# A change to a kernel

A Trainium2 kernel in raw Bass. Each change is traced through the code before it is run; then its result is given, and at the end why.

## The inputs

The reference program's inputs, by name, type and shape:

~~~text
x: float32 [4, 512, 256]
ctx_1024: float32 [4, 1024, 256]
L0_xattn_cos: float32 [1024, 32]
L0_xattn_sin: float32 [1024, 32]
L0_xattn_ln_lat_g: float32 [256]
L0_xattn_ln_lat_b: float32 [256]
L0_xattn_ln_ctx_g: float32 [256]
L0_xattn_ln_ctx_b: float32 [256]
L0_xattn_Wq: float32 [256, 1024]
L0_xattn_Wkv: float32 [256, 2048]
L0_xattn_Wo: float32 [1024, 256]
L0_xattn_bo: float32 [256]
L0_ffn_router_w: float32 [8, 256]
L0_ffn_router_b: float32 [8]
L0_ffn_expert_w: float32 [8, 256, 256]
L0_ffn_expert_b: float32 [8, 256]
L1_xattn_Wq: float32 [256, 16, 64]
L1_xattn_bq: float32 [16, 64]
L1_xattn_Wk: float32 [256, 16, 64]
L1_xattn_bk: float32 [16, 64]
L1_xattn_Wv: float32 [256, 16, 64]
L1_xattn_bv: float32 [16, 64]
L1_xattn_Wo: float32 [16, 64, 256]
L1_xattn_bo: float32 [256]
L1_ffn_Wq: float32 [256, 512]
L1_ffn_Wk: float32 [256, 512]
L1_ffn_Ws: float32 [256, 40]
L1_ffn_Wd: float32 [256, 40]
L1_ffn_Wv: float32 [5, 256, 64]
L1_ffn_Wo: float32 [5, 64, 256]
~~~

## The kernel

This version passes the check below. Parts that the changes do not touch are left out, as marked.

~~~python
from contextlib import ExitStack
from dataclasses import dataclass
from math import exp
import concourse.bass as bass
from concourse import mybir
P = 128
D = 256
NQ = 512
QT = NQ // P
DH = 64
EPS = 1e-5
CLIP = 11.0
# ... lines 13 to 16 left out
class Links:
    X: object
# ... lines 19 to 27 left out
def take_moments(nc, dve, tiles, sems, src, n, base):
    stats, mv, varr, _, _, carrier = tiles
    norm_steps, var_ready, _ = sems
    for t in range(n):
        nc.vector.bn_stats(stats[:, t, :], src(t)).then_inc(norm_steps, 1)
    dve.wait_ge(norm_steps, base + n)
    nc.vector.memset(carrier[:, :], 0.0)
    for t in range(n):
# ... lines 36 to 42 stand in the diff
    for of, k in [("x", 0), ("x", 1), ("c", 0)] if latent else [("x", 0)]:
        tiles = range(0, QT if of == "x" else KT, 2)
        out += [("stat", b, of, k, t) for t in tiles] + [("aggr", b, of, k), ("newton", b, of, k)]
        out += [("rows", b, of, k, t) for t in tiles]
    return out
def context_plan(latent, B, NP, KT):
    steps, parts = B * NP, KT // 2
    front, between, mid, tail, late = ([[] for _ in range(steps * parts)] for _ in range(5))
    def put(where, s, d, *items):
        where[s * parts + d] += items
    def turn(b, of, ch, g=0):
        return ("turn", b, of, ch, g)
    for s in range(steps):
        b, p = divmod(s, NP)
        more = s + 1 < steps
        if latent and s > 0:
            put(late, s, 0, ("norm", s - 1))
        if p == 0 and b:
            for t, d in enumerate((1, 2, 3, 3) if latent else (2, 2, 3, 3)):
                put(late, s, d, ("out", b - 1, t))
            put(late, s, 3, ("store", b - 1))
# ... lines 64 to 67 left out
        if p == 0 and b + 1 < B:
# ... lines 69 to 98 left out
        if s == 0:
            put(tail, s, 0, ("V", 0, 0), ("V", 0, 1), ("K", 1, 1), ("fold",))
            put(tail, s, 1, ("V", 0, 2), ("V", 0, 3))
        group, half = divmod(s + 2, 2)
        if group < steps // 2:
            if group * 2 // NP == b:
                for i in range(2):
                    put(tail, s, 2 * i, ("V", group, 2 * half + i))
            elif half == 1:
                for t in range(parts):
                    put(tail, s, t, ("V", group, t))
        entering = p == NP - 2 and b + 1 < B
        if entering:
            n = b + 1
            put(tail, s, 0, turn(n, "c", 0, 0), ("sum", s - 1))
            put(tail, s, 1, ("norm", s - 1), turn(n, "c", 1, 0), turn(n, "c", 0, 1))
            put(tail, s, 2, ("K", s + 2, 0), turn(n, "c", 1, 1), turn(n, "x", 0))
            put(tail, s, 3, turn(n, "x", 1), ("K", s + 2, 1), ("shift", s + 1), ("q", s + 2))
            continue
        if s > 0:
            put(tail, s, 0, ("sum", s - 1))
            put(tail, s, 1, ("norm", s - 1))
        if s + 2 < steps:
            put(tail, s, 1, ("K", s + 2, 0))
            put(tail, s, 2, ("q", s + 2))
            put(tail, s, 3, ("K", s + 2, 1))
# ... lines 125 to 130 stand in the diff
        for k, item in enumerate(items):
            late[first + k * room // len(items)].insert(0, item)
    first = norm_items(latent, 0, KT)
    turns = [turn(0, "x", ch) for ch in range(2)], [turn(0, "c", ch, g) for g in range(KT // 4) for ch in range(2)]
    if latent:
        plan = [("load", 0), ("wload", 0), ("wload", 1)] + first + [("wsplit", 0), ("wsplit", 1)] + turns[0] + turns[1]
        plan += [("q", 0)] + [("kv", 0, t) for t in range(2)] + [("kT", 0, 0), ("kv", 0, 2), ("kv", 0, 3)]
    else:
        at = first.index(("newton", 0, "x", 0))
        plan = [("constants",)] + first[:at] + [("wsplit", 0), ("wsplit", 1), ("wload", 2), ("wload", 3)] + turns[1][:2]
        plan += first[at:] + turns[1][2:] + [("K", 0, 0), ("K", 0, 1)] + turns[0] + [("q", 0), ("wsplit", 2), ("wsplit", 3)]
        maxima = [("max", 0, qt, i, h) for i in range(KT // 4) for qt in range(QT) for h in range(2)]
        plan += maxima[:6] + [("K", 1, 0)] + maxima[6:12] + [("q", 1)] + maxima[12:] + [("shift", 0)]
    for n in range(steps * parts):
        s, d = divmod(n, parts)
        scores = [("S", s, 2 * d), *between[n], ("S", s, 2 * d + 1)]
        behind = [("AV", *divmod(s * KT + 2 * d - 2 + i, KT)) for i in range(2)] if n else []
        if d == 0 and s:
            behind.append(("evac", s - 1))
        clips = [("clip", s, 2 * d + i) for i in range(2)] if latent else []
        adds = [("add", s, 2 * d + i) for i in range(2)]
        if d == 0 and not latent:
            plan += behind + front[n] + scores + mid[n]
        else:
            plan += front[n] + scores + mid[n] + behind
# ... lines 156 to 162 stand in the diff
        while plan[behind][0] != "norm" and units < BANKS - 1:
            units += plan[behind][0] in RING
            behind += 1
        plan.insert(behind, ("guess", item[1]))
    return plan
def context_layer(nc, name, latent, x_in, x_out, context, weights, B, NP, KT, links):
# ... lines 169 to 172 left out
    HEAD = (slice(0, DH), slice(DH, P))
# ... lines 174 to 179 left out
    lone = None if latent else B * NP - 1
    plan = context_plan(latent, B, NP, KT)
    SPLIT = ("q", "kT", "K") if latent else ("turn", "q", "K")
    units = [item for item in plan if item[0] in RING]
    unit = {item: n for n, item in enumerate(units)}
    split = {item: n + 1 for n, item in enumerate(i for i in plan if i[0] in SPLIT)}
    turning = {item: n + 1 for n, item in enumerate(i for i in plan if i[0] == "turn")}
    rounds = {item: n + 1 for n, item in enumerate(i for i in plan if i[0] == "aggr")}
    norm_steps_after, rows_before, n, done = {}, {}, 0, 0
    for item in plan:
        if item[0] in ("stat", "aggr", "newton"):
# ... lines 191 to 197 left out
    with ctx:
        def sb(label, shape, dt=fp32):
            return ctx.enter_context(nc.sbuf_tensor(f"{name}_{label}", shape, dt))
        def sem(label):
            return ctx.enter_context(nc.semaphore(f"{name}_{label}"))
        X, XN, C, WRAW = links.X, links.XN, links.C, links.WRAW
# ... lines 204 to 213 left out
        VN = [sb(f"VN{i}", [P, KT, VW]) for i in range(2)]
        OT, WO, bo = sb("OT", [P, NP, NQ]), sb("WO", [P, NP, D]), sb("bo", [P, D])
# ... lines 216 to 231 left out
        scores = [ctx.enter_context(nc.psum_tensor(f"{name}_scores{i}", [P, 2, NQ], fp32)) for i in range(2)]
        outT = ctx.enter_context(nc.psum_tensor(f"{name}_outT", [P, NQ], fp32))
        ring = [ctx.enter_context(nc.psum_tensor(f"{name}_ring{i}", [P, 512], fp32)) for i in range(BANKS)]
# ... lines 235 to 237 left out
        wo_loaded, evacuated = sem("wo_loaded"), sem("evacuated")
        norm_steps, var_ready, rsqrt_ready = sem("norm_steps"), sem("var_ready"), sem("rsqrt_ready")
        rows_ready = sem("rows_ready")
        w_high, w_split = sem("w_high"), sem("w_split")
        full, free = sem("full"), [sem(f"free{i}") for i in range(BANKS)]
        high, turn_low = sem("high"), sem("turn_low")
        v_copied, rotated, k_turned = sem("v_copied"), sem("rotated"), sem("k_turned")
# ... lines 245 to 250 stand in the diff
        p_ready = clipped if latent else exp_done
        CONSTANTS = 6 if latent else 3
        MADE, EARLY = 4, 3
        def bank_of(item):
            return ring[unit[item] % BANKS]
        def freed(item):
            return free[unit[item] % BANKS], unit[item] // BANKS + 1
        def tile_no(s, t):
            return s * KT + t
        def adds_until(t, mine):
            return max(mine.index(t), 1)
        block = ctx.enter_context(nc.Block())
        @block.sync
        def _(sp):
            def constant(dst, src, columns=False):
                sp.dma_start(dst, src, allow_slow_non_contiguous=columns).then_inc(const_loaded, 16)
            def constants():
# ... lines 268 to 276 left out
                sp.dma_start(WO[:, :, :], weights["Wo"].rearrange("(c p) n -> p c n", p=P)).then_inc(wo_loaded, 16)
                sp.dma_start(bo[:, :], weights["bo"].rearrange("(a n) -> a n", a=1).broadcast_to([P, D])).then_inc(wo_loaded, 16)
            for item in plan:
# ... lines 280 to 302 left out
                elif kind == "ahead":
                    sp.wait_ge(full, last_turn[B - 1] + 1)
                    sp.wait_ge(x_stored, 16)
                    links.ahead(sp)
                elif kind == "xload":
                    b = item[1]
                    if b:
                        sp.wait_ge(x_stored, 16 * b)
                    elif links.before:
                        sp.wait_ge(links.before, 16 * B)
# ... lines 313 to 320 stand in the diff
            nc.gpsimd.memset(ident[:, :], 0.0).then_inc(const_set, 1)
            pool.wait_ge(const_set, 1)
            nc.gpsimd.affine_select(out=ident[:, :], in_=ident[:, :], compare_op=ALU.not_equal, fill=1.0, base=0,
                                    pattern=[[-1, P]], channel_multiplier=1).then_inc(const_made, 1)
# ... lines 325 to 328 left out
            for item in plan:
# ... lines 330 to 335 left out
                elif kind == "wsplit":
                    p = item[1]
                    cols = slice(p * P, (p + 1) * P)
# ... lines 339 to 344 left out
                elif kind == "fold":
                    pool.wait_ge(const_loaded, 16 * CONSTANTS)
                    pool.wait_ge(const_made, MADE)
                    nc.gpsimd.tensor_tensor(OT[:, 0:2, :].rearrange("p c (q m) -> p (c q) m", m=P),
                                            bqkv[:, 2, :].unsqueeze(2).broadcast_to([P, NP, P]),
                                            ones[:, 0:1].unsqueeze(1).broadcast_to([P, NP, P]), ALU.mult).then_inc(biased, 1)
                elif kind == "xload":
                    b = item[1]
                    pool.wait_ge(x_loaded, 16 * (b + 1))
                    pool.wait_ge(wo_loaded, 32)
                    if not latent:
                        pool.wait_ge(*freed(("fold",)))
                    nc.gpsimd.tensor_tensor(X[:, :, :], X[:, :, :], bo[:, :].unsqueeze(1).broadcast_to([P, QT, D]), ALU.add)\
                      .then_inc(biased, 1)
# ... lines 359 to 361 left out
                elif kind == "kv":
                    _, s, t = item
                    n = s * (KT // 2) + t
                    pool.wait_ge(*freed(item))
                    nc.gpsimd.tensor_tensor(KR[:, 2 * t:2 * t + 2, :], rot1s[n % 2][:, :, :], rot2s[n % 2][:, :, :], ALU.add)\
                      .then_inc(rotated, 1)
                elif kind == "add" and item[1] != lone and item[2] in BY_POOL[1:]:
# ... lines 369 to 372 left out
                    if j == 1:
                        if s:
                            pool.wait_ge(full, unit["sum", s - 1] + 1)
# ... lines 376 to 381 left out
                elif kind == "norm" and not latent:
# ... lines 383 to 388 left out
                    nc.gpsimd.tensor_tensor(OT[:, p, :], OT[:, p, :], newt[:, :], ALU.mult).then_inc(normed, 1)
        @block.scalar
        def _(act):
# ... lines 392 to 395 left out
            for item in plan:
# ... lines 397 to 451 left out
                elif kind == "kv":
                    _, s, t = item
                    if s >= 2 and t == 0:
                        act.wait_ge(av_done, tile_no(s - 1, 0))
                    src = bank[:, :].rearrange("p (s n) -> p s n", s=2)
                    nc.scalar.activation(VN[s % 2][:, 2 * t:2 * t + 2, :], src[:, :, 128:256], ACT.Copy).then_inc(v_copied, 1)
                elif kind == "V":
                    _, group, t = item
                    if group >= 2 and t == 0:
                        act.wait_ge(av_done, tile_no(2 * group - 2, 0))
# ... lines 462 to 480 left out
                elif kind == "evac":
                    s = item[1]
                    b, p = divmod(s, NP)
                    act.wait_ge(av_done, tile_no(s + 1, 0))
                    if b and p == 0:
                        act.wait_ge(full, unit["out", b - 1, QT - 1] + 1)
                    if s == 0 and not latent:
                        act.wait_ge(*freed(("fold",)))
                    nc.scalar.activation(OT[:, p, :], outT[:, :], ACT.Copy).then_inc(evacuated, 1)
                elif kind == "sum":
                    s = item[1]
                    if s:
                        act.wait_ge(normed, s)
# ... lines 494 to 496 left out
                elif kind == "norm" and not latent:
                    s = item[1]
                    act.wait_ge(*freed(("sum", s)))
                    nc.scalar.activation(newt[:, :], newt[:, :], ACT.Copy, scale=-1.0, bias=2.0).then_inc(corrected, 1)
        @block.vector
        def _(dve):
            for item in plan:
# ... lines 504 to 517 left out
                elif kind == "aggr":
# ... lines 519 to 525 left out
                    nc.vector.tensor_scalar(varr[:, 0:n], mv[:, 0:n, 1], EPS, None, ALU.add).then_inc(var_ready, 1)
# ... lines 527 to 542 left out
                elif kind == "turn":
# ... lines 544 to 546 left out
                    if latent:
                        dve.wait_ge(*freed(item))
# ... lines 549 to 554 left out
                elif kind == "fold":
                    dve.wait_ge(full, unit[item] + 1)
                    nc.vector.tensor_tensor(bo[:, :], bank[:, 0:D], bo[:, :], ALU.add).then_inc(taken, 1)
# ... lines 558 to 569 left out
                elif kind == "kv":
# ... lines 571 to 574 left out
                    K = bank[:, :].rearrange("p (s n) -> p s n", s=2)[:, :, 0:128]
# ... lines 576 to 589 left out
                elif kind == "max":
                    _, s, qt, i, h = item
                    dve.wait_ge(full, unit[item] + 1)
                    nc.vector.reduce_max(part[:, qt, h, i:i + 1], bank[:, :], AX.X).then_inc(taken, 1)
                    if (qt, i, h) == (QT - 1, KT // 4 - 1, 1):
                        for behind in (("max", s, qt - 1, i, 1), ("max", s, qt, i, 0), item):
                            dve.wait_ge(*freed(behind))
                        nc.vector.reduce_max(top[:, :, :], part[:, :, :, :], AX.X).then_inc(max_steps, 1)
# ... lines 598 to 606 left out
                elif kind == "add" and item[2] in BY_DVE[1:]:
# ... lines 608 to 611 left out
                    if j == 1:
                        if s:
                            dve.wait_ge(full, unit["sum", s - 1] + 1)
# ... lines 615 to 620 left out
                elif kind == "add" and item[1] == lone and item[2]:
# ... lines 622 to 624 left out
                    if t == 1:
                        dve.wait_ge(full, unit["sum", s - 1] + 1)
# ... lines 627 to 629 left out
                    nc.vector.tensor_tensor(acc_pool[:, :, :], first[:, :, :], probs[g % PROBS][:, :, :], ALU.add)\
                      .then_inc(dve_added, 1)
                elif kind == "guess":
                    s = item[1]
                    total = ring[unit["sum", s] % BANKS]
                    dve.wait_ge(guessed, s + 1)
                    if s and not latent:
                        dve.wait_ge(normed, s)
                    nc.vector.tensor_tensor(newt[:, :], total[:, :], guess[:, :], ALU.mult).then_inc(free[unit["sum", s] % BANKS], 1)
                elif kind == "norm" and latent:
                    s = item[1]
                    b, p = divmod(s, NP)
                    dve.wait_ge(*freed(("sum", s)))
                    nc.vector.scalar_tensor_tensor(out=newt[:, :], in0=newt[:, :], scalar=-2.0, in1=guess[:, :],
                                                   op0=ALU.add, op1=ALU.mult).then_inc(newt_steps, 1)
                    dve.wait_ge(newt_steps, s + 1)
                    dve.wait_ge(evacuated, s + 1)
                    nc.vector.scalar_tensor_tensor(out=OT[:, p, :], in0=OT[:, p, :], scalar=-1.0, in1=newt[:, :],
                                                   op0=ALU.mult, op1=ALU.mult).then_inc(normed, 1)
                elif kind == "out":
                    _, b, t = item
# ... lines 651 to 656 stand in the diff
            def product(out, passes):
                for i, (still, moving) in enumerate(passes):
                    last = nc.tensor.matmul(out, still, moving, start=i == 0, stop=i == len(passes) - 1)
                return last
            def three(highs, lows, highs2, lows2):
                return [pair for a, al, w, wl in zip(highs, lows, highs2, lows2) for pair in ((a, w), (a, wl), (al, w))]
            def turned(item):
                if latent:
                    pe.wait_ge(turn_low, turning[item])
                else:
                    pe.wait_ge(*freed(item))
            for item in plan:
                kind = item[0]
                if kind in RING:
                    bank = bank_of(item)
                    if unit[item] >= BANKS:
                        pe.wait_ge(free[unit[item] % BANKS], unit[item] // BANKS)
                if kind == "turn":
# ... lines 675 to 684 left out
                elif kind == "fold":
                    pe.wait_ge(biased, 1)
                    pe.wait_ge(wo_loaded, 32)
                    product(bank[:, 0:D], [(OT[:, p // 4, p % 4 * P:p % 4 * P + P], WO[:, p, :]) for p in range(NP)]).then_inc(full, 1)
# ... lines 689 to 704 left out
                elif kind in ("kv", "V"):
# ... lines 706 to 715 left out
                    for k in range(2):
                        ts = slice((2 * t + k) * P, (2 * t + k + 1) * P)
# ... lines 718 to 727 left out
                elif kind == "max":
                    _, s, qt, i, h = item
                    if (qt, h) == (0, 0):
                        pe.wait_ge(*freed(("q", s)))
                        pe.wait_ge(*freed(("K", s, i)))
# ... lines 733 to 742 left out
                elif kind == "S":
# ... lines 744 to 747 left out
                    if t == 0:
                        pe.wait_ge(*freed(("q", s)))
                        if not latent:
                            pe.wait_ge(*freed(("K", s, 0)))
                            pe.wait_ge(*freed(("K", s, 1)))
                            pe.wait_ge(*freed(("shift", s)))
                    if latent and t % 4 == 0:
                        pe.wait_ge(*freed(("kT", s, t // 4)))
# ... lines 756 to 768 left out
                elif kind == "AV":
                    _, s, t = item
                    g = tile_no(s, t)
                    pe.wait_ge(p_ready, g + 1)
                    if latent:
                        pe.wait_ge(v_copied, s * (KT // 2) + t // 2 + 1)
                        V, at = VN[s % 2], 0
                    else:
                        pe.wait_ge(*freed(("V", s // 2, t // 2)))
                        V, at = VN[s // 2 % 2], s % 2 * P
                    if t == 0 and s:
                        pe.wait_ge(evacuated, s)
                    for h in range(2):
                        last = nc.tensor.matmul(outT[HEAD[h], :], V[:, t, at + h * DH:at + (h + 1) * DH],
                                                probs[g % PROBS][:, h, :], start=t == 0, stop=t == KT - 1)
                    last.then_inc(av_done, 1)
                elif kind == "sum":
# ... lines 786 to 790 left out
                    elif BY_POOL:
                        pe.wait_ge(pool_added, (s + 1) * POOL_ADDS)
                    accs = [acc_dve] * bool(BY_DVE) + [acc_pool] * bool(BY_POOL)
                    for acc in accs:
                        for h in range(2):
# ... lines 796 to 801 stand in the diff
                    if t == 0:
                        pe.wait_ge(normed, (b + 1) * NP)
                        pe.wait_ge(wo_loaded, 32)
                    product(bank[:, 0:D], [(OT[:, c, ts], WO[:, c, :]) for c in range(NP)]).then_inc(full, 1)
SELF_RING = ("turn", "gate", "q", "K", "max", "shift", "sum", "back", "mixT", "out")
def self_plan(B, NP, KT):
    steps, parts = B * NP, 4
    front, before, tail, late = ([[] for _ in range(steps * parts)] for _ in range(4))
    def put(where, s, d, *items):
        where[s * parts + d] += items
    for s in range(steps):
        b, p = divmod(s, NP)
        more = b + 1 < B
        if s + 1 < steps:
# ... lines 816 to 820 left out
        if s + 2 < steps:
            put(tail, s, 0, ("K", s + 2))
            put(tail, s, 2, ("q", s + 2))
        if s:
            front[s * parts].insert(0, ("recip", s - 1))
            put(tail, s, 1, ("back", s - 1))
            put(late, s, 2, ("mask", s - 1, 1), ("mask", s - 1, 0))
# ... lines 828 to 857 left out
        for k, item in enumerate(items):
            late[first + k * parts // len(items)].append(item)
    plan = [("wload",), ("gload",)] + norm_items(False, 0, KT)
# ... lines 861 to 871 left out
    last = steps - 1
# ... lines 873 to 876 left out
def self_layer(nc, name, x_in, x_out, weights, B, NP, KT, links):
# ... lines 878 to 887 left out
    plan = self_plan(B, NP, KT)
# ... lines 889 to 894 left out
    for item in plan:
        if item[0] in ("stat", "aggr", "newton", "rows"):
            n += {"stat": 2, "aggr": QT, "newton": 4, "rows": 2}[item[0]]
            norm_steps_after[item] = n
    steps = B * NP
# ... lines 900 to 906 left out
    with ctx:
        def sb(label, shape, dt=fp32):
            return ctx.enter_context(nc.sbuf_tensor(f"{name}_{label}", shape, dt))
        def sem(label):
            return ctx.enter_context(nc.semaphore(f"{name}_{label}"))
        X, XN = links.X, links.XN
        XTH, XTL = ([sb(f"XT{part}{i}", [P, 2, NQ], f32r) for i in range(2)] for part in "HL")
        WRAW, GRAW = sb("WRAW", [P, 2, 2, INNER]), sb("GRAW", [P, 2, NGATE])
# ... lines 915 to 921 left out
        VN = [sb(f"VN{i}", [P, QT, 2, DH]) for i in range(2)]
        v_part = sb("v_part", [P, QT, 2, DH])
        OT = [sb(f"OT{i}", [P, NQ]) for i in range(2)]
# ... lines 925 to 927 left out
        mixedT, WO = sb("mixedT", [P, 3, NQ]), sb("WO", [P, 3, D])
# ... lines 929 to 939 left out
        scores = [ctx.enter_context(nc.psum_tensor(f"{name}_scores{i}", [P, 2, NQ], fp32)) for i in range(2)]
        outT = ctx.enter_context(nc.psum_tensor(f"{name}_outT", [P, NQ], fp32))
        ring = [ctx.enter_context(nc.psum_tensor(f"{name}_ring{i}", [P, 512], fp32)) for i in range(BANKS)]
        rows_loaded, x_stored = links.rows_loaded, links.stored
        x_loaded, w_loaded, g_loaded, wo_loaded = (sem(n) for n in ("x_loaded", "w_loaded", "g_loaded", "wo_loaded"))
# ... lines 945 to 947 left out
        full, free = sem("full"), [sem(f"free{i}") for i in range(BANKS)]
# ... lines 949 to 952 left out
        rows_masked, rows_gated = sem("rows_masked"), sem("rows_gated")
        gate_exp, gate_steps, v_steps = sem("gate_exp"), sem("gate_steps"), sem("v_steps")
        mix_steps, ident_rounded = sem("mix_steps"), sem("ident_rounded")
        MADE = 7
        def bank_of(item):
            return ring[unit[item] % BANKS]
        def freed(item):
            return free[unit[item] % BANKS], unit[item] // BANKS + 1
        def tile_no(s, t):
            return s * KT + t
        block = ctx.enter_context(nc.Block())
        @block.sync
        def _(sp):
            for item in plan:
                kind = item[0]
                if kind == "load":
                    b = item[1]
                    sp.wait_ge(full, unit["turn", b - 1, "x", 1, 0] + 1)
# ... lines 971 to 976 left out
                elif kind == "gload":
# ... lines 978 to 985 left out
                    sp.dma_start(WO[:, 0:2, :], weights["Wo"][0:256, :].rearrange("(c p) n -> p c n", p=P)).then_inc(wo_loaded, 16)
                    sp.dma_start(WO[0:64, 2, :], weights["Wo"][256:320, :]).then_inc(wo_loaded, 16)
                elif kind == "xload":
# ... lines 989 to 991 left out
                    else:
                        sp.wait_ge(links.before, 16 * B)
                    sp.dma_start(X[:, :, :], x_in[b * NQ:(b + 1) * NQ, :].rearrange("(t p) d -> p t d", p=P)).then_inc(x_loaded, 16)
                elif kind == "store":
                    b = item[1]
                    for t in range(QT - BANKS, QT):
                        sp.wait_ge(*freed(("out", b, t)))
                    sp.dma_start(x_out[b * NQ:(b + 1) * NQ, :].rearrange("(t p) d -> p t d", p=P), X[:, :, :]).then_inc(x_stored, 16)
            sp.wait_ge(x_stored, 16 * B)
        @block.gpsimd
        def _(pool):
            nc.gpsimd.memset(WO[:, 2, :], 0.0).then_inc(const_set, 1)
# ... lines 1004 to 1013 left out
            for item in plan:
# ... lines 1015 to 1029 left out
                elif kind == "add" and item[2] in BY_POOL[1:]:
# ... lines 1031 to 1034 left out
                    if j == 1:
                        if s:
                            pool.wait_ge(full, unit["sum", s - 1] + 1)
# ... lines 1038 to 1044 left out
        def _(act):
# ... lines 1046 to 1048 left out
            for item in plan:
# ... lines 1050 to 1072 left out
                elif kind == "sigm":
                    b = item[1]
                    for t in range(QT - BANKS, QT):
                        act.wait_ge(*freed(("gate", b, t)))
# ... lines 1077 to 1083 left out
                elif kind == "K":
                    s = item[1]
                    nc.scalar.activation(KH[s % 3][:, :], bank[:, :], ACT.Copy).then_inc(high, 1)
                elif kind == "shift":
                    nc.scalar.activation(NM[item[1] % 2][:, :], bank[:, :], ACT.Copy).then_inc(taken, 1)
                elif kind == "S":
                    _, s, t = item
                    g = tile_no(s, t)
# ... lines 1092 to 1099 left out
                    nc.scalar.activation(probs[g % PROBS][:, :, :], scores[g % 2][:, :, :], ACT.Exp, scale=SCALE)\
                      .then_inc(exp_done, 1)
                elif kind == "evac":
                    s = item[1]
                    act.wait_ge(av_done, tile_no(s + 1, 0))
                    if s >= 2:
                        act.wait_ge(full, unit["back", s - 2] + 1)
                    nc.scalar.activation(OT[s % 2][:, :], outT[:, :], ACT.Copy).then_inc(evacuated, 1)
                elif kind == "back":
                    s = item[1]
                    nc.scalar.activation(natural[s % 2][:, :, :, :].rearrange("p t h k -> p (t h k)"), bank[:, :], ACT.Copy)\
                      .then_inc(taken, 1)
                elif kind == "mask" and item[2] in (0, 2):
                    _, s, t = item
                    if t == 0:
                        act.wait_ge(*freed(("back", s)))
                        act.wait_ge(scales_made, s + 1)
                        if s >= 2:
                            act.wait_ge(mix_steps, mix_before[s - 1])
                    for e in range(EXPERTS):
# ... lines 1120 to 1122 left out
                    last.then_inc(rows_masked, 1)
# ... lines 1124 to 1128 left out
        def _(dve):
# ... lines 1130 to 1132 left out
            for item in plan:
                kind = item[0]
                if kind in SELF_RING:
                    bank = bank_of(item)
                    taken = free[unit[item] % BANKS]
# ... lines 1138 to 1145 left out
                elif kind == "aggr":
# ... lines 1147 to 1152 left out
                    nc.vector.tensor_scalar(varr[:, :], mv[:, :, 1], EPS, None, ALU.add).then_inc(var_ready, 1)
                elif kind == "newton":
# ... lines 1155 to 1160 left out
                    nc.vector.tensor_scalar(newton[2][:, :], newton[1][:, :], -0.5, 1.5, ALU.mult, ALU.add).then_inc(norm_steps, 1)
# ... lines 1162 to 1179 left out
                elif kind == "max":
                    _, s, qt, h = item
                    dve.wait_ge(full, unit[item] + 1)
                    nc.vector.reduce_max(part[:, qt, h:h + 1], bank[:, :], AX.X).then_inc(taken, 1)
                    if (qt, h) == (QT - 1, 1):
                        for behind in (("max", s, qt - 1, 1), ("max", s, qt, 0), item):
                            dve.wait_ge(*freed(behind))
                        nc.vector.tensor_scalar(negtop[:, :, :, :], part[:, :, :].unsqueeze(3).broadcast_to([P, QT, 2, DH]),
                                                -1.0 / DH, None, ALU.mult).then_inc(max_steps, 1)
                elif kind == "rank":
# ... lines 1190 to 1193 left out
                    if j == 0:
                        for t in range(QT - BANKS, QT):
                            dve.wait_ge(*freed(("gate", b, t)))
# ... lines 1197 to 1219 left out
                elif kind == "vmix":
# ... lines 1221 to 1224 left out
                    V = VN[s % 2]
                    if e == 0 and s >= 2:
                        dve.wait_ge(av_done, tile_no(s - 1, 0))
# ... lines 1228 to 1233 left out
                    if e:
                        dve.wait_ge(v_steps, base + 2 * e)
                        nc.vector.tensor_tensor(V[:, :, :, :], V[:, :, :, :], v_part[:, :, :, :], ALU.add).then_inc(v_steps, 1)
                elif kind == "add" and item[2] in BY_DVE[1:]:
                    _, s, t = item
                    g = tile_no(s, t)
                    j = BY_DVE.index(t)
                    dve.wait_ge(exp_done, g + 1)
                    if j == 1:
                        if s:
                            dve.wait_ge(full, unit["sum", s - 1] + 1)
                        first = probs[tile_no(s, BY_DVE[0]) % PROBS]
# ... lines 1246 to 1248 left out
                    nc.vector.tensor_tensor(acc_dve[:, :, :], first[:, :, :], probs[g % PROBS][:, :, :], ALU.add)\
                      .then_inc(dve_added, 1)
                elif kind == "recip":
                    s = item[1]
                    b, p = divmod(s, NP)
                    total = bank_of(("sum", s))
                    dve.wait_ge(full, unit["sum", s] + 1)
                    nc.vector.reciprocal(recip[:, :, :], total[:, 0:2 * QT].rearrange("p (t h) -> p t h", h=2))\
                      .then_inc(free[unit["sum", s] % BANKS], 1)
                    dve.wait_ge(*freed(("sum", s)))
                    if s >= 2:
                        dve.wait_ge(rows_masked, 2 * (s - 1))
                        dve.wait_ge(rows_gated, 2 * (s - 1))
                    gates = rank[b % 2][:, :, HEADS + 2 * p:HEADS + 2 * p + 2, :]
                    nc.vector.tensor_tensor(scaled[s % 2][:, :, :, :], gates,
                                            recip[:, :, :].unsqueeze(3).broadcast_to([P, QT, 2, EXPERTS]), ALU.mult)\
                      .then_inc(scales_made, 1)
                elif kind == "mask" and item[2] in (1, 3):
                    _, s, t = item
                    if t == 1:
                        dve.wait_ge(*freed(("back", s)))
                        dve.wait_ge(scales_made, s + 1)
                        if s >= 2:
                            dve.wait_ge(mix_steps, mix_before[s - 1])
                    nc.vector.tensor_tensor(masked[s % 2][:, t, :, :, :],
                                            natural[s % 2][:, t, :, :].unsqueeze(1).broadcast_to([P, EXPERTS, 2, DH]),
                                            scaled[s % 2][:, t, :, :].rearrange("p h e -> p e h").unsqueeze(3)
                                            .broadcast_to([P, EXPERTS, 2, DH]), ALU.mult).then_inc(rows_gated, 1)
                elif kind == "mix":
                    _, s, h = item
                    b, p = divmod(s, NP)
                    by = mixed[b % 2][:, :, 0:NV].rearrange("p t (e k) -> p t e k", e=EXPERTS)
                    if h == 0:
                        if p == 0 and b >= 2:
                            dve.wait_ge(full, unit["mixT", b - 2, QT - 1] + 1)
                        dve.wait_ge(rows_masked, 2 * (s + 1))
                        dve.wait_ge(rows_gated, 2 * (s + 1))
                        if s:
                            dve.wait_ge(mix_steps, mix_before[s])
                        nc.vector.tensor_tensor(by, by if p else masked[s % 2][:, :, :, 1, :], masked[s % 2][:, :, :, 0, :], ALU.add)\
                          .then_inc(mix_steps, 1)
                    elif p:
                        dve.wait_ge(mix_steps, mix_before[s] + 1)
                        nc.vector.tensor_tensor(by, by, masked[s % 2][:, :, :, 1, :], ALU.add).then_inc(mix_steps, 1)
                elif kind == "out":
# ... lines 1294 to 1296 left out
                    nc.vector.tensor_tensor(X[:, t, :], bank[:, 0:D], X[:, t, :], ALU.add).then_inc(taken, 1)
        @block.tensor
        def _(pe):
# ... lines 1300 to 1306 left out
            for item in plan:
                kind = item[0]
                if kind in SELF_RING:
                    bank = bank_of(item)
                    if unit[item] >= BANKS:
                        pe.wait_ge(free[unit[item] % BANKS], unit[item] // BANKS)
                if kind == "turn":
# ... lines 1314 to 1318 left out
                elif kind == "gate":
                    _, b, t = item
                    ts = slice(t * P, (t + 1) * P)
                    pe.wait_ge(w_split, wsplits["gsplit",])
                    pe.wait_ge(*freed(("turn", b, "x", 1, 0)))
                    product(bank[:, 0:NGATE], three(*([T[b % 2][:, ch, ts] for ch in range(2)] for T in (XTH, XTL)),
                                                    *([T[:, ch, :] for ch in range(2)] for T in (GH, GL)))).then_inc(full, 1)
                elif kind in ("q", "K"):
# ... lines 1327 to 1331 left out
                    pe.wait_ge(*freed(("turn", b, "x", 1, 0)))
                    product(bank[:, :], three(*([T[:, ch, which, cols] for ch in range(2)] for T in (WH, WL)),
                                              *([T[b % 2][:, ch, :] for ch in range(2)] for T in (XTH, XTL)))).then_inc(full, 1)
                elif kind == "max":
                    _, s, qt, h = item
                    if (qt, h) == (0, 0):
                        pe.wait_ge(*freed(("q", s)))
                        pe.wait_ge(*freed(("K", s)))
# ... lines 1340 to 1349 left out
                elif kind == "S":
                    _, s, t = item
                    g = tile_no(s, t)
                    if t == 0:
                        pe.wait_ge(*freed(("q", s)))
                        pe.wait_ge(*freed(("K", s)))
                        pe.wait_ge(*freed(("shift", s)))
# ... lines 1357 to 1403 left out
                elif kind == "out":
                    _, b, t = item
                    ts = slice(t * P, (t + 1) * P)
                    if t == 0:
                        pe.wait_ge(wo_loaded, 32)
                        for i in range(QT - BANKS, QT):
                            pe.wait_ge(*freed(("mixT", b, i)))
                    product(bank[:, 0:D], [(mixedT[:, c, ts], WO[:, c, :]) for c in range(3)]).then_inc(full, 1)
def expert_plan(B):
    UNITS = QT * ROUTED // 2
    plan = [("constants",), ("xload", 0), ("stats", 0), ("wturn", 0), ("wturn", 1), ("wturn", 2), ("bias",), ("newton", 0), ("rows", 0)]
# ... lines 1415 to 1436 left out
def expert_layer(nc, name, x_in, x_out, weights, B, raw, raw_loaded, weights_ahead, links):
# ... lines 1438 to 1442 left out
    BANKS = 5
    NORM_STEPS = 2 * QT + 5
    ROUTE_STEPS = 10
    plan = expert_plan(B)
# ... lines 1447 to 1450 left out
    with ctx:
        def sb(label, shape, dt=fp32):
            return ctx.enter_context(nc.sbuf_tensor(f"{name}_{label}", shape, dt))
        def sem(label):
            return ctx.enter_context(nc.semaphore(f"{name}_{label}"))
        XN = links.XN
        X = [links.X if (B - 1 - b) % 2 == 0 else None for b in range(B)]
        other = sb("X", [P, QT, D])
        X = [tile or other for tile in X]
# ... lines 1460 to 1484 left out
        full, free = sem("full"), [sem(f"free{i}") for i in range(BANKS)]
        turn_full, turn_high, turn_done = sem("turn_full"), sem("turn_high"), sem("turn_done")
        route_full, route_steps, exp_done, first_added = sem("route_full"), sem("route_steps"), sem("exp_done"), sem("first_added")
        def bank_of(item):
            return ring[unit[item] % BANKS]
        def freed(item):
            return free[unit[item] % BANKS], unit[item] // BANKS + 1
        block = ctx.enter_context(nc.Block())
        @block.sync
        def _(sp):
            for item in plan:
# ... lines 1496 to 1511 left out
                elif kind == "xload":
                    b = item[1]
                    sp.wait_ge(links.before, 16 * (B if X[b] is links.X else b + 1))
# ... lines 1515 to 1518 left out
                elif kind == "store":
                    b = item[1]
                    for k in range(QT * PAIRS - BANKS, QT * PAIRS):
                        sp.wait_ge(*freed(("unit", b, k)))
# ... lines 1523 to 1529 left out
                elif kind == "ahead":
                    sp.wait_ge(turn_full, 2 * B)
# ... lines 1532 to 1559 left out
        def _(act):
            for item in plan:
                kind = item[0]
                if kind == "wturn":
                    ch, pair = item[1] % 2, item[1] // 2
                    act.wait_ge(w_full, unit[item] + 1)
                    nc.scalar.activation(W[0][:, ch, pair * 512:pair * 512 + 512], bank_of(item)[:, :], ACT.Copy).then_inc(w_high, 1)
# ... lines 1567 to 1589 left out
        def _(dve):
            def normed(b, n, ins):
# ... lines 1592 to 1596 left out
            for item in plan:
# ... lines 1598 to 1614 left out
                elif kind == "wturn":
# ... lines 1616 to 1618 left out
                    nc.vector.tensor_tensor(W[1][:, ch, cols], bank_of(item)[:, :], W[0][:, ch, cols].bitcast(fp32), ALU.subtract)\
                      .then_inc(free[unit[item] % BANKS], 1)
# ... lines 1621 to 1657 left out
                elif kind == "unit":
# ... lines 1659 to 1663 left out
                    if pair:
                        dve.wait_ge(*freed(("unit", b, k - 1)))
                    for i in range(2):
                        e = 2 * pair + i
                        ins = nc.vector.scalar_tensor_tensor(out=X[b][:, t, :], in0=bank_of(item)[:, i * D:(i + 1) * D],
# ... lines 1669 to 1673 left out
                        else:
                            ins.then_inc(free[unit[item] % BANKS], 1)
        @block.tensor
        def _(pe):
            pe.wait_ge(ident_made, 1)
            for item in plan:
# ... lines 1680 to 1702 left out
                elif kind == "route":
# ... lines 1704 to 1708 left out
                    for t in range(QT):
                        ts = slice(t * P, (t + 1) * P)
# ... lines 1711 to 1714 left out
                elif kind == "unit":
                    _, b, k = item
                    t, pair = divmod(k, PAIRS)
                    ts, es = slice(t * P, (t + 1) * P), slice(pair * 512, pair * 512 + 512)
# ... lines 1719 to 1742 left out
def build(nc, ins, out):
    B, S, _ = ins["x"].shape
    assert S == NQ
    KEYS = ins["ctx_1024"].shape[1]
    between = [nc.dram_tensor(f"x_after_{i}", (B * S, D), mybir.dt.float32).ap() for i in range(3)]
# ... lines 1748 to 1752 left out
    with lasting:
        def sb(stack, label, shape):
            return stack.enter_context(nc.sbuf_tensor(label, shape, fp32))
        def sem(label):
            return lasting.enter_context(nc.semaphore(label))
        X, XN = sb(lasting, "X", [P, QT, D]), sb(lasting, "XN", [P, QT, D])
        C, WRAW = sb(contexts, "C", [P, KEYS // P, D]), [sb(contexts, f"WRAW{i}", [P, 2, 3 * P]) for i in range(2)]
        spare = sb(experts_rows, "expert_rows", [P, ROUTED, D])
        stored, rows_loaded = ({n: sem(f"{n}_{label}") for n in names} for label in ("x_stored", "rows_loaded"))
        c_loaded = {n: sem(f"{n}_c_loaded") for n in ("latent", "cross")}
        w_loaded = {n: [sem(f"{n}_w_loaded{i}") for i in range(2)] for n in ("latent", "cross")}
# ... lines 1764 to 1796 left out
def kernel(**inputs):
# ... lines 1798 to 1803 left out
    for name in _INS:
        a = _np.ascontiguousarray(inputs[name])
        arrays[f"in_{name}_dram"] = a
        ins[name] = nc.dram_tensor(f"in_{name}_dram", a.shape, _mybir.dt.from_np(a.dtype), kind="ExternalInput").ap()
# ... lines 1808 to 1812 left out
~~~

## The check

Each version is built for the chip and then run in the instruction-level simulator with its race detector on. The run must end, and the outputs must be finite and agree with the reference within bounds. A version can fail by a data race, a semaphore race, a deadlock, NaN or inf, wrong values, a read of memory that it has not written, or a refusal by the build. The simulator fills memory that was never written with NaN and refuses most reads of bytes that still belong to an earlier tile. The race detector takes semaphore waits and drains, with what follows from them, as order. Queue order serves between TensorE's matmuls and transposes, except in the row-tile case below; on another engine it does not order a compute instruction's write after an earlier compute instruction's read, whatever the distance. It also counts as data races, when nothing orders them, two engines on one PSUM bank and 32-partition quadrant, reads included; two matmuls from different row tiles of one tiling mode into one bank and quadrant; and two Pool instructions in which different Q7 cores both read or both write the same 16 partitions, the cores being counted from each operand's start partition. A wait on an engine's compute instruction covers its earlier compute instructions. Most reads of SBUF or PSUM bytes last written under another tensor's name are refused, padding included.

## Change 1, to the kernel above

~~~diff
--- before.py
+++ after.py
@@ -36,7 +36,7 @@
         nc.vector.bn_aggr(mv[:, t, :], stats[:, t, :]).then_inc(norm_steps, 1)
     dve.wait_ge(norm_steps, base + 2 * n)
     nc.vector.tensor_scalar(varr[:, 0:n], mv[:, 0:n, 1], EPS, None, mybir.AluOpType.add).then_inc(var_ready, 1)
-RING = ("turn", "fold", "q", "kv", "kT", "K", "V", "max", "shift", "sum", "out")
+RING = ("turn", "fold", "q", "kv", "kT", "K", "V", "max", "shift", "sum", "out", "early")
 BANKS = 3
 def norm_items(latent, b, KT):
     out = []
@@ -125,6 +125,8 @@
         if more:
             put(tail, s, 3, ("shift", s + 1))
     put(front, steps - 4, 0, ("ahead",))
+    for j in range(QT // 2):
+        put(tail, steps - 1, 2 + j, ("early", j))
     for b in range(1, B):
         items, first = norm_items(latent, b, KT), ((b - 1) * NP + 1) * parts
         room = (NP - 3 if latent else NP - 4) * parts
@@ -156,7 +158,7 @@
         plan += clips + tail[n] + adds + late[n]
     last = steps - 1
     plan += [("AV", last, KT - 2), ("AV", last, KT - 1), ("evac", last), ("sum", last), ("norm", last)]
-    plan += [("out", B - 1, t) for t in range(QT)] + [("store", B - 1)]
+    plan += [("final", t) for t in range(QT)] + [("store", B - 1)]
     for item in [i for i in plan if i[0] == "sum"]:
         behind = plan.index(item) + 1
         units = 0
@@ -245,6 +247,7 @@
         s_full, exp_done, clipped, av_done = sem("s_full"), sem("exp_done"), sem("clipped"), sem("av_done")
         dve_added, pool_added = sem("dve_added"), sem("pool_added")
         ln_done, guessed, newt_steps, normed = sem("ln_done"), sem("guessed"), sem("newt_steps"), sem("normed")
+        completed, finished = sem("completed"), sem("finished")
         corrected = sem("corrected")
         biased, max_steps, ident_rounded = sem("biased"), sem("max_steps"), sem("ident_rounded")
         norm_tiles, norm_sems = (stats, mv, varr, rstd, newton, carrier), (norm_steps, var_ready, rsqrt_ready)
@@ -313,8 +316,11 @@
                     sp.dma_start(X[:, :, :], x_in[b * NQ:(b + 1) * NQ, :].rearrange("(t p) d -> p t d", p=P)).then_inc(x_loaded, 16)
                 elif kind == "store":
                     b = item[1]
-                    for t in range(QT - BANKS, QT):
-                        sp.wait_ge(*freed(("out", b, t)))
+                    if b == B - 1:
+                        sp.wait_ge(finished, QT)
+                    else:
+                        for t in range(QT - BANKS, QT):
+                            sp.wait_ge(*freed(("out", b, t)))
                     sp.dma_start(x_out[b * NQ:(b + 1) * NQ, :].rearrange("(t p) d -> p t d", p=P), X[:, :, :]).then_inc(x_stored, 16)
         @block.gpsimd
         def _(pool):
@@ -651,6 +657,12 @@
                     dve.wait_ge(biased, b + 1 + (not latent))
                     dve.wait_ge(full, unit[item] + 1)
                     nc.vector.tensor_tensor(X[:, t, :], bank[:, 0:D], X[:, t, :], ALU.add).then_inc(taken, 1)
+                elif kind == "final":
+                    t = item[1]
+                    dve.wait_ge(biased, B + (not latent))
+                    dve.wait_ge(completed, t + 1)
+                    nc.vector.tensor_tensor(X[:, t, :], bank_of(("early", t // 2))[:, t % 2 * D:t % 2 * D + D], X[:, t, :], ALU.add)\
+                      .then_inc(finished, 1)
         @block.tensor
         def _(pe):
             pe.wait_ge(const_made, EARLY)
@@ -796,6 +808,18 @@
                             last = nc.tensor.matmul(bank[HEAD[h], :], ones[:, :], acc[:, h, :], start=acc is accs[0],
                                                     stop=acc is accs[-1])
                     last.then_inc(full, 1)
+                elif kind == "early":
+                    pe.wait_ge(wo_loaded, 32)
+                    pe.wait_ge(normed, B * NP - 1)
+                    for i in range(2):
+                        ts = slice((2 * item[1] + i) * P, (2 * item[1] + i + 1) * P)
+                        for p in range(NP - 1):
+                            nc.tensor.matmul(bank[:, i * D:(i + 1) * D], OT[:, p, ts], WO[:, p, :], start=i == 0 and p == 0, stop=False)
+                elif kind == "final":
+                    t = item[1]
+                    pe.wait_ge(normed, B * NP)
+                    nc.tensor.matmul(bank_of(("early", t // 2))[:, t % 2 * D:t % 2 * D + D], OT[:, NP - 1, t * P:(t + 1) * P],
+                                     WO[:, NP - 1, :], start=False, stop=True).then_inc(completed, 1)
                 elif kind == "out":
                     _, b, t = item
                     ts = slice(t * P, (t + 1) * P)
~~~

### Trace

1. The hunks in order.
- `RING` gains "early": unit numbers, banks `ring[0..2]`, `full`/`free` bookkeeping.
- `context_plan` puts `("early", 0)` in the tail of the last step at part 2 and `("early", 1)` at part 3.
- The last batch's four `out` items become `("final", t)`, which are not in `RING`.
- Two semaphores are added per context layer: `completed`, `finished`.
- The sync store waits on `finished` for the last batch and on `free` for the others.
- The vector engine gains a `final` branch: it reads half of an early bank and reads and writes `X[:, t, :]`.
- The tensor engine gains an `early` branch (chunks 0..NP-2 of `OT`/`WO`) and a `final` branch (chunk NP-1).

2. Shapes. The fold uses `OT[:, 0:2, :]` viewed as NP blocks of 128, so 2*512/128 = 8 and NP = 8. QT = 4. C holds KEYS // P tiles; with `ctx_1024` that gives KT = 8 and parts = 4, so `tail` at parts 2 and 3 exists. There are two early items, each covering two query tiles: early 0 holds t = 0 in columns 0:256 and t = 1 in columns 256:512; early 1 holds t = 2 and t = 3. A ring tile is `[P, 512]` fp32, 2 KiB per partition, exactly one bank.

3. Can a later ring unit take an early bank before the finals read it? On the cross path the last step's units end with `("sum", last-1)` at part 0, early 0 at part 2, early 1 at part 3, then `("sum", last)`. With the first numbered u, these take banks u, u+1, u+2 and u+3 modulo 3. The last sum returns to the bank of the previous sum, whose free comes from `guess`. No `out` of the last batch follows. The early units raise no `free`, and no later unit waits for their banks. For latent the placing of the previous sum is in lines left out, but the only printed unit after early 1 is the last sum, and early 0, early 1 and that sum take three banks if they are consecutive. No clash shows here.

4. Does `early` enter its bank safely? The common lines apply: `pe.wait_ge(free[unit[item] % BANKS], unit[item] // BANKS)`, so the earlier user of the bank has been released.

5. Are the `OT` reads ready? `pe.wait_ge(normed, B * NP - 1)` covers all steps except the last. The norms of chunks 0..6 of the last batch are therefore complete, and chunk 7 is not read. The evacuation of the last step writes `OT[:, 7, :]`, which shares no bytes with those reads. `WO` is covered by `wo_loaded` at 32.

6. Could that wait stall the tensor queue for ever? On the cross path `norm` of step last-1 sits at part 1 and its sum at part 0, both ahead of early 0 at part 2; the inserted `guess` stands no later than that norm. For latent, `put(late, s, 0, ("norm", s - 1))` also precedes part 2. What those norms need from the tensor engine stands earlier in the plan. No cycle shows.

7. Accumulation bits. The first matmul of an early item has `start=i == 0 and p == 0`. Per the Trainium skill's PSUM page, such a matmul clears the bits of the whole bank on the quadrants it writes; the output spans all 128 partitions, so all four quadrants are cleared.
- i = 0, p = 0: columns 0:256 overwritten, bits set.
- i = 0, p = 1..6: added.
- i = 1, p = 0: `start=False`, bits of columns 256:512 clear, so it overwrites.
- i = 1, p = 6: added.
The final then adds chunk 7 with `start=False` to set bits. The sum over eight chunks is complete, with no stale partial sum. By these bits, values come out right if nothing collides.

8. Now the tail, with numbers. The tensor engine runs, after `pe.wait_ge(normed, B * NP)`:
- final 0: writes early-0 bank, columns 0:256, `completed` becomes 1;
- final 1: writes early-0 bank, columns 256:512, `completed` becomes 2;
- final 2: writes early-1 bank, columns 0:256, 3;
- final 3: writes early-1 bank, columns 256:512, 4.
The same `normed` wait stands before each and is already met after the first, so the queue has nothing else between final 0 and final 1.

9. The vector engine for t = 0 waits `dve.wait_ge(completed, t + 1)`, that is 1, then reads `bank_of(("early", 0))[:, 0:256]`. Question: what orders this read against final 1's write to columns 256:512 of that same bank? The read's wait is met by final 0 alone. Final 1 waits on `normed` only, which no `final` of the vector engine raises; the read raises `finished`, and only the sync engine waits on that. Nothing holds the read until final 1 completes, and nothing holds final 1 until the read completes. The columns differ, but both accesses span partitions 0..127, so bank and quadrants coincide. The skill's PSUM page says that a tensor write and a vector read collide by bank and quadrant, disjoint columns included, and that hardware does not arbitrate. The check counts such an unordered pair as a data race.

10. Does another wait close it by accident? `dve.wait_ge(biased, B + (not latent))` concerns the X addition made by the Pool engine, not the tensor engine's final 1. The preceding vector instruction, the last norm or its neighbour, comes before `normed` reaches its end, so it gives no order after final 1. The pair stays open. Pair t = 2 and t = 3 repeats it on the early-1 bank: a read at `completed` 3 against a write raising it to 4. The reads at t = 1 and t = 3 are ordered after both writes of their banks.

11. In the replaced code each `out` had its own ring unit, and a unit in an occupied bank waited on `free`, so a bank was never read while another product was being written into it. Two query tiles now share one bank with one semaphore step each.

12. The remaining places. The store waits `finished` at QT = 4, raised once per final, so X is complete before it is sent. `unit["out", b - 1, QT - 1]` in `evac` is taken with b at most B-1, hence batch B-2 at most, which still exists in the plan. Vector output to SBUF with one PSUM input and one SBUF input is legal. Lines left out that might name the last batch's `out` cannot be judged here.

13. Weighing. Accumulation bits, ring rotation and queue order all hold as printed. The single fault is the early bank read by the vector engine at `completed` 1 (and 3) while the next final writes that bank. It depends on no special schedule: the ordering edge is missing on every one, in both context layers. The forecast is a PSUM bank race reported by the detector.

Verdict before the run: it fails with a data race (chance of passing: 4 in 100).

### Result

The version deadlocked.

~~~text
DeadlockException: Deadlock detected!
simulate(): machine quiescent with 23 timeline(s) still parked — deadlock:
  Core 0: ACT is stuck at I-2423 (EventSemaphore, just before kernel.py:500): latent_full (Sem127) is 292 and must be >= 294. Everything found on this core that adds to it has run; PE I-10810 (Matmult, kernel.py:808) is the last in program order.
  Core 0: SP is stuck at I-126 (DMACopy, kernel.py:324): latent_finished (Sem147) is 0 and must be >= 4. DVE I-4848 (TensorTensor, kernel.py:664) would add 1, but comes 5 instructions after I-4840, where DVE is stuck; 3 more instructions would add to it.
  Core 0: PE is stuck at I-10812 (Matmult, kernel.py:821): latent_normed (Sem145) is 31 and must be >= 32. DVE I-4845 (TensorScalarPtr, kernel.py:653) would add 1, but comes 3 instructions after I-4840, where DVE is stuck.
  Cor
~~~

## Why change 1 failed

Another version passed the same check. Against the failing version (the hunks that bear on the fault; 7 others are left out):

~~~diff
--- before.py
+++ after.py
@@ -256,6 +256,8 @@
         MADE, EARLY = 4, 3
         def bank_of(item):
             return ring[unit[item] % BANKS]
+        def out_bank(t):
+            return bank_of(("early", t))[:, 0:D] if t < 2 else scores[tile_no(B * NP - 1, KT - 1) % 2][:, t - 2, 0:D]
         def freed(item):
             return free[unit[item] % BANKS], unit[item] // BANKS + 1
         def tile_no(s, t):
@@ -808,18 +810,18 @@
                             last = nc.tensor.matmul(bank[HEAD[h], :], ones[:, :], acc[:, h, :], start=acc is accs[0],
                                                     stop=acc is accs[-1])
                     last.then_inc(full, 1)
-                elif kind == "early":
+                elif kind in ("early", "behind"):
+                    t = item[1]
                     pe.wait_ge(wo_loaded, 32)
                     pe.wait_ge(normed, B * NP - 1)
-                    for i in range(2):
-                        ts = slice((2 * item[1] + i) * P, (2 * item[1] + i + 1) * P)
-                        for p in range(NP - 1):
-                            nc.tensor.matmul(bank[:, i * D:(i + 1) * D], OT[:, p, ts], WO[:, p, :], start=i == 0 and p == 0, stop=False)
+                    for p in range(NP - 1):
+                        last = nc.tensor.matmul(out_bank(t), OT[:, p, t * P:(t + 1) * P], WO[:, p, :], start=p == 0, stop=False)
+                    if kind == "early":
+                        last.then_inc(full, 1)
                 elif kind == "final":
                     t = item[1]
                     pe.wait_ge(normed, B * NP)
-                    nc.tensor.matmul(bank_of(("early", t // 2))[:, t % 2 * D:t % 2 * D + D], OT[:, NP - 1, t * P:(t + 1) * P],
-                                     WO[:, NP - 1, :], start=False, stop=True).then_inc(completed, 1)
+                    nc.tensor.matmul(out_bank(t), OT[:, NP - 1, t * P:(t + 1) * P], WO[:, NP - 1, :], start=False, stop=True)                      .then_inc(completed, 1)
                 elif kind == "out":
                     _, b, t = item
                     ts = slice(t * P, (t + 1) * P)
~~~

`full` is a running count of ring units. `RING` now holds "early", so `units` and `unit` number both early items. The printed ring branches end in `.then_inc(full, 1)`, and waits ask for `unit[item] + 1`. The new early branch issues its matmuls without any increment, so every later threshold is too high by the number of early items before it: two.

The message gives the arithmetic. ACT needs `latent_full` 294, which fits the last sum as unit 293, with the earlies as 291 and 292. Units 0 to 290 raise 291 and the sum raises one more: 292. PE I-10810, the last adder, has run.

The rest follows. PE waits for `normed` 32 at the first `final` and has 31; the norm that would raise it is behind DVE I-4840, likely the last `guess` at `dve.wait_ge(guessed, s + 1)`, which ACT must release. SP waits on `finished`.

The curing lines are `if kind == "early":` and `last.then_inc(full, 1)`, one increment per early unit; "behind" is outside `RING` and rightly gets none. This is a cure. The rule comes from the code's own counting, confirmed by the message. A chip would hang too (not run): the Trainium skill's page on debugging hangs names unsatisfiable semaphore waits as a cause.

The trace in hindsight. No step counted `full`. Step 1 listed "`full`/`free` bookkeeping", and step 3 noted that "The early units raise no `free`", but the same question was not asked of `full`. Step 6 then concluded "No cycle shows", having looked only at what the early wait itself needs; it did not test whether the last sum's consumer could start. `unit = {item: n for n, item in enumerate(units)}`, the waits on `unit[item] + 1` and the new branch, which has no `then_inc`, showed the shortfall of two.

Steps 8 and 12 ran the finals as if reachable; PE stops before the first. Step 13 is false where it calls the race "The single fault": the missing increments of `full` are another, and they stop the run before the race can occur.

Step 10 calls the last norm a vector instruction; that holds for latent only, since on the cross path Pool raises `normed`. Its conclusion stands.

The race of step 9 is in the printed code, but the run stopped earlier, so it was not run. The passing version lacks it: `out_bank` gives each query tile its own 2 KiB bank.

To carry over. When a new kind joins a list whose position sets semaphore thresholds, count the increments of each semaphore so numbered, and compare the total with the next wait after the new items.
